# A change to a kernel

A Trainium2 kernel in raw Bass. Each change is traced through the code before it is run; then its result is given, and at the end why.

## The inputs

From the reference program:

~~~python
kernel_name = 'mk_macaron_d1_jaxref_r4_230e6f'
~~~

The reference program's inputs, by name, type and shape:

~~~text
L0_attn_X: float32 [1, 4096, 256]
L0_attn_Wq: float32 [256, 256]
L0_attn_Wk: float32 [256, 256]
L0_attn_Wv: float32 [256, 256]
L0_attn_Wo: float32 [256, 256]
L0_attn_We: float32 [32, 256]
L0_ffn_w_gate: float32 [704, 256]
L0_ffn_w_up: float32 [704, 256]
L0_ffn_w_down: float32 [256, 704]
~~~

## The kernel

This version passes the check below. Parts that the changes do not touch are left out, as marked.

~~~python
from contextlib import ExitStack, contextmanager
import numpy as np
import concourse.bass as bass
from concourse import mybir
F32 = mybir.dt.float32
F32R = mybir.dt.float32r
I32 = mybir.dt.int32
ALU = mybir.AluOpType
ACT = mybir.ActivationFunctionType
AX = mybir.AxisListType
P = 128
T = 4096
TT = T // P
D = 256
KD = D // P
H = 16
# ... lines 17 to 23 left out
QB = 512
NQB = T // QB
# ... lines 26 to 28 left out
HEADS = 2
STEPS = H // HEADS * NQB
# ... lines 31 to 56 left out
def has_next(b):
    return not isinstance(b, int) or b + 1 < NQB
# ... lines 59 to 71 left out
def weights_phase(nc, sem, weights, ident, x_all, x_in, stats, out_w):
    wg, wu, wd, wq, wk, wv, wo, we = weights
    with ExitStack() as ctx:
# ... lines 75 to 78 left out
        raw = [sb(f"raw{m}", [P, width]) for m, width in enumerate(WIDTH)]
        xn = [sb(f"w_xn{m}", [P, width]) for m, width in enumerate(WIDTH)]
        step_sb = [sb(f"w_step{m}", [P, width]) for m, width in enumerate(WIDTH)]
        scale_sb = [sb(f"w_scale{m}", [P, nb]) for m, nb in enumerate(NB)]
# ... lines 83 to 88 left out
        inv = [small_ps[:, n * 96:n * 96 + nb] for n, nb in enumerate(NB)]
# ... lines 90 to 95 left out
        X_LOADS = 4
# ... lines 97 to 102 left out
        for m, name in enumerate(["q", "k", "v", "o"]):
            turns = [(raw_attn[m][:, r, k * P:(k + 1) * P], P, k * D + r * P) for k in range(KD) for r in range(KD)]
            units.append((3 + m, turns, KD * D, out_w[name + "_hi"].rearrange("p a b -> p (a b)"), out_w[name + "_lo"].rearrange("p a b -> p (a b)")))
        turns = [(raw_e[:, k * P:(k + 1) * P], DE, k * DE) for k in range(KD)]
        units.append((7, turns, KD * DE, out_w["e_hi"][:, :, 0:DE], out_w["e_lo"][:, :, 0:DE]))
        def gate_up_units(m, tiles, col):
            for k in range(KD):
                turns = [(raw[m][:, t * D + k * P:t * D + (k + 1) * P], P, t * P) for t in range(tiles)]
                cols = slice(col, col + tiles * P)
                units.append((m, turns, tiles * P, out_w["gu_hi"][:, k, cols], out_w["gu_lo"][:, k, cols]))
        def down_units():
            for k in range(0, KI, 4):
                n = min(4, KI - k)
                turns = [(raw[2][:, r * IP + (k + j) * P:r * IP + (k + j + 1) * P], P, j * D + r * P) for j in range(n) for r in range(KD)]
                units.append((2, turns, n * D, out_w["d_hi"][:, k:k + n, :].rearrange("p a b -> p (a b)"), out_w["d_lo"][:, k:k + n, :].rearrange("p a b -> p (a b)")))
# ... lines 118 to 123 left out
        with nc.Block() as block:
            @block.sync
            def _(sp):
# ... lines 127 to 134 left out
                for c in range(X_LOADS):
                    tiles = slice(c * TT // X_LOADS, (c + 1) * TT // X_LOADS)
                    sp.dma_start(x_all[:, tiles, :], xv[:, tiles, :]).then_inc(x_loaded[c], 16)
            @block.gpsimd
            def _(pool):
                pool.memset(ident[:, :], 0.0).then_inc(ident_ready, 1)
                pool.wait_ge(ident_ready, 1)
                pool.affine_select(out=ident[:, :], in_=ident[:, :], compare_op=ALU.not_equal, fill=1.0,
                                   base=0, pattern=[[-1, P]], channel_multiplier=1).then_inc(ident_ready, 1)
# ... lines 144 to 162 left out
            def _(dve):
# ... lines 164 to 209 left out
            def _(pe):
                pe.wait_ge(ident_ready, 2)
                for u, (m, turns, *_) in enumerate(units):
                    if m < 2:
                        pe.wait_ge(w_back, m + 1)
                    elif m == 2:
# ... lines 216 to 224 left out
            def _(act):
                for m, w in enumerate([wq, wk, wv, wo]):
# ... lines 227 to 273 left out
def ffn_phase(nc, sem, tag, x_all, norm, ident, reload, w, out, saves, x_spill):
    stats, mean, var, tmp, rstd, root = norm
    with ExitStack() as ctx:
# ... lines 277 to 324 left out
        with nc.Block() as block:
            @block.sync
            def _(sp):
                if out is not None:
# ... lines 329 to 342 left out
            def _(pool):
# ... lines 344 to 366 left out
            def _(dve):
# ... lines 368 to 391 left out
                def statistics(t):
                    if out is None:
# ... lines 394 to 476 left out
                if out is None:
                    dve.wait_ge(stats_ready, TT)
            @block.scalar
            def _(act):
# ... lines 481 to 543 left out
            def _(pe):
# ... lines 545 to 561 left out
                def turn_h(t, n):
# ... lines 563 to 568 left out
                    elif not is_first(t):
# ... lines 570 to 582 left out
                if reload is not None:
# ... lines 584 to 620 left out
class Queries:
    COARSE = (3, 2)
    def __init__(self, sem, slots, late_slots, scratch):
        self.scratch = scratch
        take = iter([slots[:, n * QB:(n + 1) * QB] for n in range(slots.shape[1] // QB)] + late_slots)
        self.coarse = [[next(take) for _ in range(count)] for count in self.COARSE]
        self.cross = [next(take) for _ in range(2)]
# ... lines 628 to 631 left out
        self.coarse_loaded = [[sem(f"coarse_queries{head}_{n}") for n in range(count)] for head, count in enumerate(self.COARSE)]
        self.cross_loaded = [sem(f"cross_queries{n}") for n in range(2)]
        self.low_loaded = [[sem(f"low_queries{head}_{n}") for n in range(2)] for head in range(HEADS)]
# ... lines 635 to 651 left out
def head_of(s, head):
    return s // NQB * HEADS + head
def tokens(s):
    return slice(s % NQB * QB, (s % NQB + 1) * QB)
# ... lines 656 to 676 left out
def projection_phase(nc, sem, x_all, norm, ident, w, area, v_all, scratch, x_spilled, first, slots):
    stats, mean, var, tmp, rstd, root = norm
    with ExitStack() as ctx:
# ... lines 680 to 698 left out
        for b in range(NQB):
            OUT.append(OUT[-1] + len(PROD) + (len(V_BANKS) if b < NQB - KEPT else 0))
        def store(eng, b, slot, part):
            n, cols = b % 2, slice(b * QB, (b + 1) * QB)
            rows = (s_hi if part == "hi" else s_lo)[n][:, slot, :].bitcast(F32)
            if slot < 4:
                place = int((part == "lo") == (slot >= 2))
                dst = scratch["qk"[slot // 2]][slot % 2 * P:(slot % 2 + 1) * P, place, cols]
            else:
                place = int(part == "lo")
                dst, rows = scratch["c_key" if slot == 4 else "c_query"][place * DE:(place + 1) * DE, cols], rows[0:DE, :]
            eng.dma_start(dst, rows).then_inc(saved[n], 16)
        with nc.Block() as block:
            @block.gpsimd
            def _(pool):
                pool.memset(slots[:, :].bitcast(F32), 0.0).then_inc(slots_filled, 1)
                pool.memset(v_all[:, :, :, DK:DK + 1], 1.0).then_inc(slots_filled, 1)
            @block.sync
            def _(sp):
                def body(b, n):
                    for slot in range(NS):
                        sp.wait_ge(hi_ready, NS * b + slot + 1)
                        sp.wait_ge(lo_ready, NS * b + slot + 1)
                        if b < NQB - 1:
                            store(sp, b, slot, "hi")
                        store(sp, b, slot, "lo")
                def wait_for_block(b):
                    sp.wait_ge(saved[b % 2], 16 * SAVES * (b // 2 + 1))
                for b in range(NQB):
# ... lines 728 to 735 left out
                    elif b in (3, 5):
# ... lines 737 to 741 left out
                for n in range(2):
                    sp.wait_ge(saved[n], 16 * SAVES * NQB // 2)
                sp.wait_ge(x_spilled, 16 * TT)
            @block.vector
            def _(dve):
# ... lines 747 to 760 left out
                def body(b, n):
# ... lines 762 to 765 left out
                    for i, (bank, scale, slot) in enumerate(SPLITS):
# ... lines 767 to 769 left out
                        dve.scalar_tensor_tensor(out=s_lo[n][:, slot, :], in0=out_ps[:, bank, :], scalar=scale, in1=s_hi[n][:, slot, :].bitcast(F32),
# ... lines 771 to 773 left out
                for b in range(NQB):
                    body(b, b % 2)
            @block.scalar
            def _(act):
# ... lines 778 to 784 left out
                def body(b, n):
                    if b >= 2:
                        act.wait_ge(saved[n], 8 * SAVES * (b - n))
                    for i, (bank, scale, slot) in enumerate(SPLITS):
# ... lines 789 to 791 left out
                        if slot == 5:
                            act.wait_ge(lo_ready, NS * b + 5)
                        act.activation(s_hi[n][:, slot, :], out_ps[:, bank, :], ACT.Copy, scale=scale).then_inc(hi_ready, 1)
                        if b == NQB - 1:
                            act.wait_ge(hi_ready, NS * b + i + 1)
                            store(act, b, slot, "hi")
                    if b >= NQB - KEPT:
                        return
                    for v, bank in enumerate(V_BANKS):
                        act.wait_ge(out_ready, OUT[b] + len(PROD) + 1 + v)
                        for i in range(2):
                            last = act.activation(v_all[:, :, b * QT + 2 * v + i, 0:DK],
                                                  out_ps[:, bank, i * D:(i + 1) * D].rearrange("p (h i) -> p h i", h=H), ACT.Copy)
                        last.then_inc(v_copied, 1)
                x_hi(0, 0)
                for b in range(NQB):
                    body(b, b % 2)
            @block.tensor
            def _(pe):
                def turn(b):
                    pe.wait_ge(xh_ready, b + 1)
                    if not is_first(b):
                        pe.wait_ge(xlo_ready, b)
                    for k in range(KD):
                        for j in range(QT):
                            last = pe.transpose(xt_ps[:, k, j * P:(j + 1) * P], xh[:, j, k * P:(k + 1) * P], ident[:, :])
                    last.then_inc(xt_ready, 1)
                def body(b, n):
                    pe.wait_ge(xlo_ready, b + 1)
                    for name, col, bank in PROD:
                        if bank == NEXT_AFTER and has_next(b):
                            turn(b + 1)
                        if not is_first(b):
                            pe.wait_ge(lo_ready, NS * (b - 1) + SPLIT_BY[bank])
                            if bank == V_BANKS[1] and b <= NQB - KEPT:
                                pe.wait_ge(v_copied, 2 * b)
                        cols = slice(col, col + P)
                        for k in range(KD):
                            last = three_products(pe, out_ps[:, bank, :], w[name + "_hi"][:, k, cols], w[name + "_lo"][:, k, cols],
                                                  xt_hi[n][:, k, :], xt_lo[n][:, k, :], k == 0, k == KD - 1)
                        last.then_inc(out_ready, 1)
                    if b >= NQB - KEPT:
                        return
                    for v, bank in enumerate(V_BANKS):
                        if v == 1:
                            pe.wait_ge(lo_ready, NS * b + SPLIT_BY[bank])
                        for i in range(2):
                            tok = slice((2 * v + i) * P, (2 * v + i + 1) * P)
                            for k in range(KD):
                                last = three_products(pe, out_ps[:, bank, i * D:(i + 1) * D], xt_hi[n][:, k, tok], xt_lo[n][:, k, tok],
                                                      w["v_hi"][:, k, :], w["v_lo"][:, k, :], k == 0, k == KD - 1)
                        last.then_inc(out_ready, 1)
                keep_running(pe, out_ps[:, V_BANKS[0], :], area[:, 0:P], area[:, 0:512], 15)
                turn(0)
                keep_running(pe, out_ps[:, V_BANKS[0], :], area[:, 0:P], area[:, 0:512], 8)
                for b in range(NQB):
                    body(b, b % KEPT)
                keep_running(pe, out_ps[:, V_BANKS[0], :], area[:, 0:P], area[:, 0:512], 32)
COARSE = 3
RING = 8
PAIRS = KT // 2
# ... lines 853 to 863 stand in the diff
            for r in range(2):
                if pattern[r][k] == "C":
                    wave.append((r, None, "coarse", products[r], count))
# ... lines 867 to 877 stand in the diff
GROUP_SEGMENTS, TILES_ENDED = group_of_waves()
# ... lines 879 to 884 stand in the diff
LOW_ROWS = M_ROW + 1 + DK
KEY_PIECES = 5
class Sums:
    ROWS = DK + 1
    BOTH = 32 + DK + 1
    def __init__(self, nc, ctx, sem, inverses, at):
        sb = lambda name, shape: ctx.enter_context(nc.sbuf_tensor(name, shape, F32))
        self.at = at
        self.ot, self.half = sb("ot", [2 * 32 + self.BOTH, QB]), sb("half", [self.BOTH, QB])
        self.total = sb("total", [self.BOTH, QB])
        self.few, self.wide = sb("few", [HEADS * DK, QB // DK]), sb("wide", [32 + DK, QB])
        self.inverses = inverses
        self.ot_ready, self.moved, self.total_ready = sem("ot_ready"), sem("ot_moved"), sem("total_ready")
        self.few_loaded, self.inv_ready, self.inv_saved = sem("few_loaded"), sem("inv_ready"), sem("inv_saved")
        self.spread, self.result_ready, self.stored, self.late_stored = sem("spread"), sem("result_ready"), sem("stored"), sem("late_stored")
    def copy_sum(self, sp, s):
        sp.wait_ge(self.total_ready, s + 1)
        for head in range(HEADS):
            row = 32 * head + DK
            sp.dma_start(self.few[channels(head), :], self.total[row:row + 1, :]).then_inc(self.few_loaded, 16)
    def save_inverse(self, sp, s):
        sp.wait_ge(self.inv_ready, s + 1)
        sp.dma_start(self.inverses[bass.ds(s, 1), :].rearrange("s (p c) -> (s p) c", p=HEADS * DK), self.few[:, :]).then_inc(self.inv_saved, 16)
    def spread_inverse(self, sp, s):
        sp.wait_ge(self.inv_saved, 16 * (s + 1))
        for head in range(HEADS):
            sp.dma_start(self.wide[32 * head:32 * head + DK, :],
                         self.inverses[bass.ds(s, 1), head * QB:(head + 1) * QB].to_broadcast([DK, QB])).then_inc(self.spread, 16)
    def store(self, sp, s, stored):
        for head in range(HEADS):
            first = head_of(s, head) * DK % P
            sp.dma_start(self.at[first:first + DK, head_of(s, head) * DK // P, tokens(s)], self.wide[32 * head:32 * head + DK, :]).then_inc(stored, 16)
    def add_halves(self, eng, s):
        eng.wait_ge(self.ot_ready, s + 2)
        eng.tensor_copy(self.half[:, :], self.ot[2 * 32:2 * 32 + self.BOTH, :]).then_inc(self.moved, 1)
        eng.wait_ge(self.moved, s + 1)
        eng.tensor_tensor(self.total[:, :], self.ot[0:self.BOTH, :], self.half[:, :], ALU.add).then_inc(self.total_ready, 1)
    def invert(self, eng, s):
        eng.wait_ge(self.few_loaded, 16 * HEADS * (s + 1))
        eng.reciprocal(self.few[:, :], self.few[:, :]).then_inc(self.inv_ready, 1)
    def multiply(self, eng, s):
        eng.wait_ge(self.spread, 16 * HEADS * (s + 1))
        eng.tensor_tensor(self.wide[:, :], self.total[0:32 + DK, :], self.wide[:, :], ALU.mult).then_inc(self.result_ready, 1)
def attention_phase(nc, sem, ident, v_all, scratch, sums, first_keys, probs, reload, first, area, second_low, parts, w):
    with ExitStack() as ctx:
        sb = lambda name, shape, dt=F32: ctx.enter_context(nc.sbuf_tensor(name, shape, dt))
        key_a = [first_keys[0], sb("key_a1", [P, T // 2], F32R)]
        key_low = [[first_keys[1], sb("key_b1", [P, T // 2], F32R)], [second_low, sb("key_d1", [P, T // 2], F32R)]]
        key_c = area[:, 2 * QB:2 * QB + T // 2]
        queries = first.queries
        tops = [sb(f"tops{n}", [P, HEADS * QT, KB]) for n in range(2)]
        neg_max = [sb(f"neg_max{n}", [P, HEADS * QT], F32R) for n in range(2)]
        fine = [ctx.enter_context(nc.psum_tensor(f"fine{n}", [P, 2, QB], F32)) for n in range(2)]
        coarse = [ctx.enter_context(nc.psum_tensor(f"coarse{n}", [P, 512], F32)) for n in range(COARSE)]
        o_ps = ctx.enter_context(nc.psum_tensor("o_ps", [P, QB], F32))
        first_banks = [fine[0][:, 0, :]] + [bank[:, :] for bank in coarse]
        idle_banks = [fine[0][:, 1, :], fine[1][:, 0, :], fine[1][:, 1, :], o_ps[:, :]]
        v_banks = [fine[1][:, n, :] for n in range(2)]
# ... lines 943 to 951 left out
        m_loaded = [[sem(f"m_loaded{head}_{n}") for n in range(2)] for head in range(HEADS)]
        late_v, late_copied, part_ready = sem("late_v"), sem("late_copied"), sem("part_ready")
        table_loaded, negated = sem("table_loaded"), sem("negated")
        fine_ready, probs_ready, pv_done = sem("fine_ready"), sem("probs_ready"), sem("pv_done")
        coarse_ready, tops_ready, neg_ready = sem("coarse_ready"), sem("tops_ready"), sem("neg_ready")
        TILES = 2 * HEADS * PAIRS
        P_LEAD, V_LEAD = 2 * TILES_IN_GROUP, 4
        C_DMAS, K_DMAS, LOW_KEYS_DMAS, M_DMAS = [16 * 4, 16 * 2], 16 * 2, 16 * 8, 16 * 2 * QT
        LATE = KEPT * QT // 2
        LATE_BLOCKS = sorted(range(NQB - KEPT, NQB), key=lambda b: b % KEPT < IN_AT)
# ... lines 962 to 964 left out
        def steps(body):
            for s in range(STEPS):
                body(s, s % 2, s // NQB % 2)
        def coarse_bank(t, idx):
            return coarse[(UNITS * t + idx + 1) % COARSE][:, :]
        def of_unit(idx):
            head, rest = divmod(idx, QT * KB)
            return head, rest // KB
        def ring(g, slot):
            return (SLOTS * g + slot) % RING
        with nc.Block() as block:
            @block.gpsimd
            def _(pool):
# ... lines 978 to 980 left out
                        if n == 0 and head == 0:
                            pool.wait_ge(late_v, QT // 2)
                        for r in range(2):
                            link(pool.memset(key_low[head][n][half_rows(r, M_ROW, 1), :].bitcast(F32), 1.0))
                link(pool.memset(sums.wide[:, :], 0.0))
                def negate(s):
                    n = s % 2
                    pool.wait_ge(queries.low_loaded[0][n], queries.LOW_DMAS * (s // 2 + 1))
                    pool.wait_ge(m_loaded[0][n], M_DMAS * (s // 2 + 1))
                    both = slice(0, HALF + LOW_ROWS)
                    pool.tensor_scalar(queries.negated[n][both, :], queries.low[0][n][both, :].bitcast(F32), -1.0, 1.0, ALU.mult, ALU.mult).then_inc(negated, 1)
                pool.wait_ge(late_copied, LATE)
                negate(0)
                for s in range(STEPS):
                    if s > 0:
                        sums.add_halves(pool, s - 1)
                    if s + 1 < STEPS:
                        negate(s + 1)
                    if s > 0:
                        sums.multiply(pool, s - 1)
                pool.wait_ge(part_ready, KD)
                pool.tensor_tensor(parts[1], sums.at[:, :, tokens(0)], parts[0].bitcast(F32), ALU.subtract).then_inc(part_ready, 1)
            @block.sync
            def _(sp):
                def load_low_keys(n, pair, head, high):
                    for r in range(2):
                        rows = channels(pair * HEADS + head)
                        if high:
                            sp.dma_start(in_blocks(key_low[head][n][half_rows(r, M_ROW + 1, DK), :]), every_other(scratch["k"][rows, 0, :], r)).then_inc(low_keys_loaded[n], 16)
                        else:
                            sp.dma_start(in_blocks(key_low[head][n][half_rows(r, 0, M_ROW), :]),
                                         every_other(scratch["k"][rows].rearrange("d two t -> (d two) t"), r)).then_inc(low_keys_loaded[n], 16)
                def load_keys(n, pair):
                    rows = slice(pair * HEADS * DK, (pair + 1) * HEADS * DK)
                    for r in range(2):
                        sp.dma_start(in_blocks(key_a[n][half_rows(r, DE, HEADS * DK), :]), every_other(scratch["k"][rows, 0, :], r)).then_inc(k_loaded[n], 16)
                def load_max(s, head):
                    n = s % 2
                    sp.wait_ge(neg_ready, HEADS * s + head + 1)
                    with nc.allow_non_contiguous_dma(reason="the maxima lie one to a partition"):
                        for r in range(2):
                            for j in range(QT):
                                sp.dma_start(queries.low[head][n][half_rows(r, M_ROW, 1), j * P:(j + 1) * P].bitcast(F32),
                                             neg_max[n][:, head * QT + j:head * QT + j + 1].bitcast(F32)).then_inc(m_loaded[head][n], 16)
                for j in range(PIECES - 2, PIECES):
                    for r in range(2):
                        first.load_keys(sp, j, r)
                for head in range(HEADS):
                    queries.load_low(sp, 0, head)
                for high in range(2):
                    load_low_keys(0, 0, 1, high)
                sp.wait_ge(late_v, QT // 2)
                for high in range(2):
                    load_low_keys(0, 0, 0, high)
# ... lines 1035 to 1041 stand in the diff
                        if s > 0:
                            queries.load_cross(sp, s + 1)
                    if s + 2 < STEPS:
                        for head in range(HEADS):
                            queries.load_coarse(sp, s + 2, head)
                    if s + 1 < STEPS:
                        load_max(s + 1, 0)
                    if s > 0:
                        sums.copy_sum(sp, s - 1)
                        sums.save_inverse(sp, s - 1)
                        if s > 1:
                            sp.wait_ge(sums.stored, 16 * HEADS * (s - 1))
                        sums.spread_inverse(sp, s - 1)
                        sp.wait_ge(sums.result_ready, s)
                        sums.store(sp, s - 1, sums.stored)
                    pair, piece = divmod(s, NQB)
                    if pair + 1 < H // HEADS and piece < KEY_PIECES:
                        if piece < KEY_PIECES - 1:
                            load_low_keys((pair + 1) % 2, pair + 1, piece // 2, piece % 2)
                        else:
                            load_keys((pair + 1) % 2, pair + 1)
                    if s in (2, 3):
                        load_positions(sp, key_a[1], 0, 0, DE, s - 2, c_loaded[1])
                    if s + 1 < STEPS:
                        load_max(s + 1, 1)
                for s in range(STEPS):
                    step(s)
                    part = s - (STEPS - NQB + 1)
                    if 0 <= part < len(reload):
                        for dst, src, loaded in reload[part]:
                            sp.dma_start(dst, src).then_inc(loaded, 16)
            @block.tensor
            def _(pe):
                def first_scores(i):
                    for n in (i, i + 1):
                        if n >= len(first_banks):
                            pe.wait_ge(tops_ready, n - len(first_banks) + 1)
                    for n in (i, i + 1):
                        t, head, q, r, kb = prologue[n]
                        coarse_product(first_banks[n % len(first_banks)], t, head, q, r, kb).then_inc(coarse_ready, 1)
                def first_v(n):
                    b, two = LATE_BLOCKS[n // (QT // 2)], n % (QT // 2)
                    if n >= len(v_banks):
                        pe.wait_ge(late_copied, n - len(v_banks) + 1)
                    for i in range(2):
                        tok = slice((2 * two + i) * P, (2 * two + i + 1) * P)
                        for k in range(KD):
                            last = three_products(pe, v_banks[n % 2][:, i * D:(i + 1) * D], first.xt_hi[b % KEPT][:, k, tok], first.xt_lo[b % KEPT][:, k, tok],
                                                  w["v_hi"][:, k, :], w["v_lo"][:, k, :], k == 0, k == KD - 1)
                    last.then_inc(late_v, 1)
                def coarse_product(bank, t, head, q, r, kb):
                    rows = half_rows(r, 0, A_ROWS + head * DK)
                    return pe.matmul(bank, queries.coarse[head][t % queries.COARSE[head]][rows, q * P:(q + 1) * P],
                                     key_a[t // NQB % 2][rows, kb * 512:(kb + 1) * 512], start=True, stop=True)
                def wait_for_coarse_queries(t, head):
                    count = queries.COARSE[head]
                    pe.wait_ge(queries.coarse_loaded[head][t % count], queries.COARSE_DMAS * (t // count + 1))
                def wait_for_unit(t, idx):
                    if idx % (QT * KB) == 0:
                        wait_for_coarse_queries(t, idx // (QT * KB))
                    if idx == 0 and t % NQB == 0:
                        pair = t // NQB
                        if pair == 1:
                            pe.wait_ge(c_loaded[1], C_DMAS[1])
                        pe.wait_ge(k_loaded[pair % 2], K_DMAS * ((pair + 1) // 2))
                    pe.wait_ge(tops_ready, UNITS * t + idx - COARSE + 1)
                def score_chunk(s, half, kp, slot, pair, r, what, at):
                    cols = slice(pair * P, (pair + 1) * P)
                    if what == "low":
                        rows = half_rows(r, 0, M_ROW + 1)
                        keys, query = key_low[0][kp][rows, cols], queries.low[0][half][rows, :]
                    elif what == "keys":
                        rows = half_rows(r, 0, A_ROWS)
                        keys, query = key_a[kp][rows, cols], queries.coarse[0][s % queries.COARSE[0]][rows, :]
                    elif what == "cross":
                        rows = half_rows(r, 0, HALF)
                        keys, query = key_c[rows, cols], queries.cross[half][rows, :]
                    else:
# ... lines 1120 to 1127 stand in the diff
                        for head in range(HEADS):
                            kt, part = 2 * (2 * g + which) + r, HEADS * r + head
                            last = pe.matmul(o_ps[32 * part:32 * part + DK + 1, :], v_all[:, head_of(s, head), kt, :], probs[:, ring(g, HEADS * head + which), r, :],
                                             start=g == 0 and which == 0, stop=g == NG - 1 and which == 1)
                    last.then_inc(pv_done, 1)
                pe.sem_inc(pv_done, V_LEAD)
                for j in range(PIECES - 2):
                    pe.wait_ge(first.keys_loaded[j], first.KEY_DMAS)
                for t, head in ((0, 0), (0, 1), (1, 0)):
                    wait_for_coarse_queries(t, head)
                done = 0
                for i in range(0, UNITS + AHEAD, 2):
                    if i in FIRST_USE:
                        pe.wait_ge(first.keys_loaded[prologue[i][4]], first.KEY_DMAS)
                    first_scores(i)
                    if i // 2 in V_AFTER:
                        first_v(done)
                        done += 1
                    elif i // 2 > V_AFTER[-1]:
                        if i // 2 == V_AFTER[-1] + 1:
                            pe.wait_ge(late_copied, LATE)
                        for _ in range(PER_PAIR):
                            for quarter, bank in enumerate(idle_banks):
                                rows = slice(quarter * 32, (quarter + 1) * 32)
                                pe.matmul(bank, key_a[0][rows, 0:P], key_a[0][rows, 0:512], start=True, stop=True)
                pe.wait_ge(late_copied, LATE)
                pe.wait_ge(c_loaded[0], C_DMAS[0])
                pe.wait_ge(filled, 9)
                pe.wait_ge(tops_ready, FINE_FREE)
                def body(s, half, kp):
                    count = s // 2 + 1
                    pe.wait_ge(queries.cross_loaded[half], queries.CROSS_DMAS * count)
                    if s % NQB == 0:
                        pe.wait_ge(low_keys_loaded[kp], LOW_KEYS_DMAS * (s // NQB // 2 + 1))
                    for g in range(NG):
                        unit = AHEAD + UNITS_IN_GROUP * g
                        t = s + 1 if unit < UNITS else s + 2
                        for which, waves in enumerate(GROUP_SEGMENTS):
                            for wave in waves:
                                for r, slot, what, at, order in wave:
                                    if slot is None:
                                        if t < STEPS:
                                            idx = unit % UNITS + order
                                            wait_for_unit(t, idx)
# ... lines 1172 to 1180 stand in the diff
                                            pe.wait_ge(m_loaded[0][half], M_DMAS * count)
                                        elif what == "old":
                                            pe.wait_ge(negated, s + 1)
                                        elif what == "new":
                                            pe.wait_ge(queries.low_loaded[1][half], queries.LOW_DMAS * count)
                                            pe.wait_ge(m_loaded[1][half], M_DMAS * count)
                                    last = score_chunk(s, half, kp, slot, 2 * g + slot % 2, r, what, at)
                                    if at == len(PARTS[slot // HEADS]) - 1:
                                        last.then_inc(fine_ready, 1)
                            if g > 0:
                                times_v(s, g - 1, which)
# ... lines 1192 to 1202 stand in the diff
                        act.wait_ge(sums.total_ready, s)
                    act.activation(sums.ot[:, :], o_ps[0:2 * 32 + sums.BOTH, :], ACT.Copy).then_inc(sums.ot_ready, 1)
                def high_part(k):
                    act.wait_ge(sums.stored, 16 * HEADS * (STEPS - NQB + 1))
                    act.activation(parts[0][:, k, :], sums.at[:, k, tokens(0)], ACT.Copy).then_inc(part_ready, 1)
                def late_copy(n):
                    act.wait_ge(late_v, n + 1)
                    for i in range(2):
                        last = act.activation(v_all[:, :, LATE_BLOCKS[n // (QT // 2)] * QT + 2 * (n % (QT // 2)) + i, 0:DK],
                                              v_banks[n % 2][:, i * D:(i + 1) * D].rearrange("p (h i) -> p h i", h=H), ACT.Copy)
                    last.then_inc(late_copied, 1)
                for j in range(PIECES - 2, PIECES):
                    for r in range(2):
                        first.load_key_positions(act, j, r)
                for n in range(LATE):
                    late_copy(n)
                    if n < 2:
                        for r in range(2):
                            load_positions(act, key_c, n * DE, (1 - n) * DE, DE, r, c_loaded[0])
                    elif n == 2:
                        for s in range(2):
                            queries.load_cross(act, s)
                act.activation(sums.few[0:1, 0:1], ident[0:1, 0:1], ACT.Exp).then_inc(table_loaded, 1)
                act.wait_ge(table_loaded, 1)
                act.sem_inc(probs_ready, P_LEAD)
# ... lines 1228 to 1245 stand in the diff
                def reduce(t, idx):
                    if t < STEPS:
                        head, q = of_unit(idx)
                        dve.wait_ge(coarse_ready, UNITS * t + idx + 1)
                        dve.tensor_reduce(tops[t % 2][:, head * QT + q, idx % KB:idx % KB + 1], coarse_bank(t, idx), AX.X, ALU.max).then_inc(tops_ready, 1)
                def first_max(i):
                    t, head, q, r, kb = prologue[i]
                    dve.wait_ge(coarse_ready, i + 1)
                    dve.tensor_reduce(tops[t][:, head * QT + q, 2 * kb + r:2 * kb + r + 1], first_banks[i % len(first_banks)], AX.X, ALU.max).then_inc(tops_ready, 1)
                def max_rows(t, head, done):
                    if t < STEPS:
                        n, mine = t % 2, slice(head * QT, (head + 1) * QT)
                        dve.wait_ge(tops_ready, UNITS * t + done)
                        if t >= 2:
                            dve.wait_ge(m_loaded[head][n], M_DMAS * (t // 2))
                        dve.tensor_reduce(neg_max[n][:, mine], tops[n][:, mine, :], AX.X, ALU.max, negate=True).then_inc(neg_ready, 1)
                for i in range(UNITS + AHEAD):
                    first_max(i)
                    for head in range(HEADS):
                        if i == HEAD_DONE[head]:
                            max_rows(0, head, HEAD_DONE[head])
                def body(s, half, kp):
                    for idx in range(AHEAD, UNITS):
                        reduce(s + 1, idx)
                        if idx == QT * KB:
                            max_rows(s + 1, 0, QT * KB)
                        if idx == INVERT_AFTER and s > 0:
                            sums.invert(dve, s - 1)
                    for idx in range(AHEAD):
                        reduce(s + 2, idx)
                        if idx == 0:
                            max_rows(s + 1, 1, UNITS)
                steps(body)
def output_phase(nc, sem, x_all, norm, w, parts, reload, x_reload, sums, more):
    stats, at = norm[0], sums.at
    with ExitStack() as ctx:
        sb = lambda name, shape, dt=F32: ctx.enter_context(nc.sbuf_tensor(name, shape, dt))
        AT, Y = 4, 3
        at_hi, at_lo = [[sb(f"o_{part}{n}", [P, KD, QB], F32R) for n in range(AT)] for part in ("at_hi", "at_lo")]
        y_ps = [ctx.enter_context(nc.psum_tensor(f"o_y_ps{n}", [P, QT, D], F32)) for n in range(Y)]
        ahi_ready, alo_ready, y_ready, x_done, stats_done = sem("o_ahi_ready"), sem("o_alo_ready"), sem("o_y_ready"), sem("o_x_done"), sem("o_stats_done")
        LAST = STEPS - 1
        def low(eng, b):
            eng.wait_ge(ahi_ready, b)
            if b > AT:
                eng.wait_ge(y_ready, b - AT + 1)
            eng.tensor_tensor(at_lo[b % AT][:, :, :], at[:, :, tokens(b)], at_hi[b % AT][:, :, :].bitcast(F32), ALU.subtract).then_inc(alo_ready, 1)
        with nc.Block() as block:
            @block.sync
            def _(sp):
                sums.copy_sum(sp, LAST)
                sums.save_inverse(sp, LAST)
                sp.wait_ge(sums.stored, 16 * HEADS * LAST)
# ... lines 1299 to 1304 left out
            def _(act):
                act.wait_ge(sums.stored, 16 * HEADS * LAST)
                for b in range(1, NQB):
                    if b == NQB - 1:
# ... lines 1309 to 1311 left out
                    act.activation(at_hi[b % AT][:, :, :], at[:, :, tokens(b)], ACT.Copy).then_inc(ahi_ready, 1)
            @block.gpsimd
            def _(pool):
                pool.wait_ge(alo_ready, 1)
                pool.wait_ge(sums.total_ready, LAST + 1)
                for b in range(2, NQB):
                    low(pool, b)
            @block.tensor
            def _(pe):
                pe.wait_ge(*reload)
                for b in range(NQB):
# ... lines 1323 to 1334 left out
            def _(dve):
# ... lines 1336 to 1342 left out
                for b in range(NQB):
# ... lines 1344 to 1352 left out
                statistics(NQB - 1)
                dve.wait_ge(stats_done, TT)
def macaron_kernel(nc, x, wq, wk, wv, wo, we, w_gate, w_up, w_down, out):
    with ExitStack() as ctx:
        sem = lambda name: ctx.enter_context(nc.semaphore(name))
        def sbufs(stack, shapes):
            return {name: stack.enter_context(nc.sbuf_tensor(name, shape, dt)) for name, (shape, dt) in shapes.items()}
        FFN_W = {"gu_hi": ([P, KD, 2 * I], F32R), "gu_lo": ([P, KD, 2 * I], F32R), "d_hi": ([P, KI, D], F32R), "d_lo": ([P, KI, D], F32R)}
        OUT_W = {"o_hi": ([P, KD, D], F32R), "o_lo": ([P, KD, D], F32R)}
        ATTN_W = {f"{n}_{part}": ([P, KD, P if n == "e" else D], F32R) for n in "vqke" for part in ("hi", "lo")}
        dram = {name: nc.dram_tensor("saved_" + name, shape, F32, kind="Internal").ap() for name, (shape, dt) in {**FFN_W, **OUT_W}.items()}
        scratch = {name: nc.dram_tensor("scratch_" + name, [rows, T], F32, kind="Internal").ap()
                   for name, rows in [("c_key", 2 * DE), ("c_query", 2 * DE)]} | {n: nc.dram_tensor("scratch_" + n, [D, 2, T], F32, kind="Internal").ap() for n in "qk"} | {"inv_sums": nc.dram_tensor("scratch_inv_sums", [STEPS, HEADS * QB], F32, kind="Internal").ap()}
# ... lines 1366 to 1388 left out
        early_sb = sbufs(ctx, {"key_a0": ([P, T // 2], F32R), "slots": ([P, 10 * QB], F32R), "turned_x": ([P, IN_AT * 2 * KD * QB], F32R), "key_b0": ([P, T // 2], F32R)})
        queries = Queries(sem, early_sb["slots"], [area[:, cols] for cols in SLOTS_IN_AREA], scratch)
        first = First(sem, early_sb["key_a0"], queries, (early_sb["turned_x"], early_sb["key_b0"]), scratch)
        projection_phase(nc, sem, x_all, norm, ident, w, area, v_all, scratch, x_spilled, first, early_sb["slots"])
        at = early_sb["turned_x"][:, :].bitcast(F32).rearrange("p (k t) -> p k t", k=KD)
        both = ctx.enter_context(ExitStack())
        sums = Sums(nc, both, sem, scratch["inv_sums"], at)
        first_keys = [early_sb["key_a0"], early_sb["key_b0"]]
        again, early = {}, []
        for keys, part in zip(first_keys, ("hi", "lo")):
            cols = 0
            for n, (shape, dt), loaded in (("d_" + part, FFN_W["d_" + part], ffn_reload), ("o_" + part, OUT_W["o_" + part], o_reload)):
                again[n] = keys[:, cols:cols + shape[1] * shape[2]].rearrange("p (a b) -> p a b", a=shape[1])
                early.append((again[n].bitcast(F32), dram[n], loaded))
                cols += shape[1] * shape[2]
        probs = x_all[:, :, :].rearrange("p t d -> p (t d)").rearrange("p (i r q) -> p i r q", r=2, q=QB)
# ... lines 1405 to 1410 left out
        attention_phase(nc, sem, ident, v_all, scratch, sums, first_keys, probs, reload, first, area, second_low, parts, w)
        again.update({n: home[:, 0:KD * 2 * I].rearrange("p (a b) -> p a b", a=KD) for n, home in (("gu_hi", early_sb["slots"]), ("gu_lo", area))})
# ... lines 1413 to 1416 left out
def kernel(**inputs):
# ... lines 1418 to 1421 left out
    for name in INS:
        a = np.ascontiguousarray(inputs[name])
        arrays[f"in_{name}"] = a
        args.append(nc.dram_tensor(f"in_{name}", a.shape, mybir.dt.from_np(a.dtype), kind="ExternalInput").ap())
    args.append(nc.dram_tensor("out_x", (1, T, D), F32, kind="ExternalOutput").ap())
    macaron_kernel(nc, *args)
    return run_bass_kernel_spmd(nc, [arrays], core_ids=[0]).results[0]["out_x"]
~~~

## The check

Each version is built for the chip and then run in the instruction-level simulator with its race detector on. The run must end, and the outputs must be finite and agree with the reference within bounds. A version can fail by a data race, a semaphore race, a deadlock, NaN or inf, wrong values, a read of memory that it has not written, or a refusal by the build. The simulator fills memory that was never written with NaN and refuses most reads of bytes that still belong to an earlier tile.

## Change 1, to the kernel above

~~~diff
--- before.py
+++ after.py
@@ -853,11 +853,13 @@
 NG = PAIRS // 2
 UNITS = HEADS * QT * KB
 AHEAD = 16
-SEGMENTS = [("CffffffC", "fCfffffC"), ("CfCfff", "CffffC")]
+SEGMENTS = [("CfffffC", "ffffCfC"), ("CfffffC", "fCfCfff")]
+TILES_OF_SEGMENT = [(0, 3), (2, 1)]
 PARTS = [["keys", "cross", "low"], ["old", "new"]]
 def group_of_waves():
     segments, ended, products, count = [], [], [0, 0], 0
-    for head, pattern in enumerate(SEGMENTS):
+    for tiles, pattern in zip(TILES_OF_SEGMENT, SEGMENTS):
+        todo = [(slot, at) for slot in tiles for at in range(len(PARTS[slot // HEADS]))]
         waves, chunks = [], [0, 0]
         for k in range(max(len(half) for half in pattern)):
             wave = []
@@ -867,11 +869,11 @@
                     products[r] += 1
                     count += 1
                 else:
-                    which, at = divmod(chunks[r], len(PARTS[head]))
-                    wave.append((r, HEADS * head + which, PARTS[head][at], at, None))
+                    slot, at = todo[chunks[r]]
+                    wave.append((r, slot, PARTS[slot // HEADS][at], at, None))
                     chunks[r] += 1
             wave.sort(key=lambda item: item[1] is None or item[3] == 0)
-            ended += [(slot, r) for r, slot, what, at, order in wave if slot is not None and at == len(PARTS[head]) - 1]
+            ended += [(slot, r) for r, slot, what, at, order in wave if slot is not None and at == len(PARTS[slot // HEADS]) - 1]
             waves.append(wave)
         segments.append(waves)
     return segments, ended
@@ -879,6 +881,15 @@
 UNITS_IN_GROUP = sum(half.count("C") for pattern in SEGMENTS for half in pattern)
 SLOTS = 2 * HEADS
 TILES_IN_GROUP = 2 * SLOTS
+GROUP_BEFORE = 3
+def tiles_until(group, slot, r):
+    if group == NG * STEPS:
+        return TILES_IN_GROUP * group - 2 + [half for s, half in TILES_ENDED if s == slot].index(r) + 1
+    e = TILES_ENDED.index((slot, r))
+    missing = 2 if group > 0 else sum(s == GROUP_BEFORE for s, _ in TILES_ENDED[:e + 1])
+    return TILES_IN_GROUP * group + e + 1 - missing
+def tiles_of_slots(group, slots):
+    return max(tiles_until(group, slot, r) for slot, r in TILES_ENDED if slot in slots)
 INVERT_AFTER = 50
 A_ROWS = DE + DK
 M_ROW = 2 * DK
@@ -1035,7 +1046,8 @@
                 for head in range(HEADS):
                     load_max(0, head)
                 def step(s):
-                    sp.wait_ge(probs_ready, P_LEAD + TILES * s)
+                    if s > 0:
+                        sp.wait_ge(probs_ready, P_LEAD + tiles_of_slots(NG * s, [GROUP_BEFORE]))
                     if s + 1 < STEPS:
                         for head in range(HEADS):
                             queries.load_low(sp, s + 1, head)
@@ -1120,8 +1132,16 @@
                         rows = half_rows(r, 0, LOW_ROWS)
                         keys, query = (key_low[0][kp][rows, cols], queries.negated[half][rows, :]) if what == "old" else (key_low[1][kp][rows, cols], queries.low[1][half][rows, :])
                     return pe.matmul(fine[slot % 2][:, r, :], keys, query, start=what == "keys", stop=what in ("low", "new"), skip_group_check=what in PARTS[1])
+                def second_of_before(group, r, what, at):
+                    if at == 0:
+                        pe.wait_ge(probs_ready, P_LEAD + tiles_until(group - 1, 1, r))
+                    s, g = divmod(group - 1, NG)
+                    last = score_chunk(s, s % 2, s // NQB % 2, GROUP_BEFORE, 2 * g + 1, r, what, at)
+                    if at == len(PARTS[1]) - 1:
+                        last.then_inc(fine_ready, 1)
                 def times_v(s, g, which):
-                    pe.wait_ge(probs_ready, P_LEAD + TILES * s + TILES_IN_GROUP * (g + 1))
+                    group = NG * s + g
+                    pe.wait_ge(probs_ready, P_LEAD + (tiles_of_slots(group, [0, 2]) if which == 0 else tiles_of_slots(group + 1, [GROUP_BEFORE])))
                     if g == 0 and which == 0:
                         pe.wait_ge(sums.ot_ready, s + 1)
                     for r in range(2):
@@ -1172,9 +1192,17 @@
                                             head, q = of_unit(idx)
                                             coarse_product(coarse_bank(t, idx), t, head, q, r, at).then_inc(coarse_ready, 1)
                                         continue
-                                    if at == 0:
-                                        earlier = TILES_ENDED.index(((slot - 2) % SLOTS, r)) + 1 - (TILES_IN_GROUP if slot < 2 else 0)
-                                        pe.wait_ge(probs_ready, P_LEAD + TILES * s + TILES_IN_GROUP * g + earlier)
+                                    group = NG * s + g
+                                    if slot == GROUP_BEFORE:
+                                        if group > 0:
+                                            second_of_before(group, r, what, at)
+                                        continue
+                                    if at == 0 and slot == 0 and group > 0:
+                                        pe.wait_ge(probs_ready, P_LEAD + tiles_until(group - 1, 2, r))
+                                    elif at == 0 and slot == 2:
+                                        pe.wait_ge(probs_ready, P_LEAD + tiles_until(group, 0, r))
+                                    elif at == 0 and slot == 1 and group > 0:
+                                        pe.wait_ge(probs_ready, P_LEAD + tiles_until(group, GROUP_BEFORE, r))
                                     if g == 0 and slot % 2 == 0:
                                         if what == "low":
                                             pe.wait_ge(queries.low_loaded[0][half], queries.LOW_DMAS * count)
@@ -1192,11 +1220,17 @@
                             elif s > 0:
                                 times_v(s - 1, NG - 1, which)
                 steps(body)
+                for at, what in enumerate(PARTS[1]):
+                    for r in range(2):
+                        second_of_before(NG * STEPS, r, what, at)
                 for which in range(2):
                     times_v(STEPS - 1, NG - 1, which)
                 keep_running(pe, coarse[0][:, :], key_a[1][half_rows(0, 0, A_ROWS), 0:P], key_a[1][half_rows(0, 0, A_ROWS), 0:512], 10)
             @block.scalar
             def _(act):
+                def exp_of_tile(group, slot, r):
+                    act.wait_ge(fine_ready, tiles_until(group, slot, r))
+                    act.activation(probs[:, ring(group - (slot == GROUP_BEFORE), slot), r, :], fine[slot % 2][:, r, :], ACT.Exp).then_inc(probs_ready, 1)
                 def take_sums(s):
                     act.wait_ge(pv_done, V_LEAD + 2 * NG * (s + 1))
                     if s > 0:
@@ -1228,18 +1262,24 @@
                 act.sem_inc(sums.ot_ready, 1)
                 def body(s, half, kp):
                     for g in range(NG):
-                        started = set()
+                        started, group = set(), NG * s + g
                         for e, (slot, r) in enumerate(TILES_ENDED):
+                            if slot == GROUP_BEFORE:
+                                if group > 0:
+                                    exp_of_tile(group, slot, r)
+                                continue
                             if slot < 2 and slot not in started:
-                                act.wait_ge(pv_done, 2 * (NG * s + g) + slot + 1)
+                                act.wait_ge(pv_done, 2 * group + slot + 1)
                                 started.add(slot)
-                            act.wait_ge(fine_ready, TILES * s + TILES_IN_GROUP * g + e + 1)
-                            act.activation(probs[:, ring(g, slot), r, :], fine[slot % 2][:, r, :], ACT.Exp).then_inc(probs_ready, 1)
+                            exp_of_tile(group, slot, r)
                             if g == 0 and e == TILES_IN_GROUP - 1 and s > 0:
                                 take_sums(s - 1)
                             if s == STEPS - 1 and g == 1 and e % SLOTS == SLOTS - 1:
                                 high_part(e // SLOTS)
                 steps(body)
+                for slot, r in TILES_ENDED:
+                    if slot == GROUP_BEFORE:
+                        exp_of_tile(NG * STEPS, slot, r)
                 take_sums(STEPS - 1)
             @block.vector
             def _(dve):
~~~

### Trace

1. The diff, hunk by hunk.
 - SEGMENTS get new patterns; TILES_OF_SEGMENT = [(0,3),(2,1)] says which slots each segment computes; `group_of_waves` uses a todo list.
 - `tiles_until` and `tiles_of_slots` map (group, slot, half) to tile counts; slot 3 (GROUP_BEFORE) is one group late.
 - sp `step`: the probs_ready wait changes and vanishes for s = 0.
 - pe: `second_of_before`, new times_v waits, new per-slot waits, a tail after `steps(body)`.
 - act: `exp_of_tile`, skip for group 0, a tail. Touched: `fine[0..1]`, `probs` ring, fine_ready, probs_ready, pv_done.

2. Waves by hand. PARTS[0] has 3 parts, PARTS[1] has 2. Segment 0 todo: (0,keys),(0,cross),(0,low),(3,old),(3,new). "CfffffC" has 5 f, "ffffCfC" has 5 f. Segment 1 todo: (2,keys),(2,cross),(2,low),(1,old),(1,new); "CfffffC" 5 f and "fCfCfff" 5 f. C count: 2+2+2+2 = 8. The old patterns gave "CffffffC" 2, "fCfffffC" 2, "CfCfff" 2, "CffffC" 2, also 8. UNITS_IN_GROUP is unchanged. Coarse order: wave by wave, r=0 then r=1. Segment 0: k0 r0 C order 0; k4 r1 C order 1; k6 r0 order 2, r1 order 3. `products[r]` per half: r0 0,1; r1 0,1; segment 1: k0 r0 (product 2, order 4), k1 r1 (2, order 5), k3 r1 (3, order 6), k6 r0 (3, order 7).

3. Does the product index still fit the coarse unit? In `idx = unit % UNITS + order`, `order` is the order within the group; `of_unit(idx)` gives q = rest // KB. KB is in omitted lines, but eight units per group and `tops[..., 4]`-style columns are consistent with KT/2*P = 2048 columns = 4 kb per half, so KB = 8, and a group is one q. Each half has kb 0..3 once. `reduce` writes column idx % KB, in issue order. Closed. The wave sort puts slot None and at==0 last: the key is `item[1] is None or item[3] == 0`, stable, so coarse issue order follows count only if no two coarse products in a wave swap; they are stable. Closed.

4. TILES_ENDED. Segment 0: r0 chars k0 C, k1 keys0, k2 cross0, k3 low0 (end (0,0)), k4 old3, k5 new3 (end (3,0)). r1: k0 keys, k1 cross, k2 low (end (0,1)), k3 old3, k4 C, k5 new3 (end (3,1)). Order: (0,1),(0,0), then k5: (3,0),(3,1). Segment 1: r0 k1..k3 slot 2 end k3; k4 old1, k5 new1. r1: k0 keys2, k2 cross2, k4 low2 end, k5 old1, k6 new1. Order: (2,0),(2,1),(1,0),(1,1). TILES_ENDED = [(0,1),(0,0),(3,0),(3,1),(2,0),(2,1),(1,0),(1,1)]. No slot None enters it.

5. `tiles_until`. Group 0: missing counts slot-3 entries through e: (0,1)=1, (0,0)=2, (2,0)=3, (2,1)=4, (1,0)=5, (1,1)=6. Group 1: e+1-2+8: (0,1)=7, (0,0)=8, (3,0)=9, (3,1)=10, (2,0)=11 ... (1,1)=14. Group NG*STEPS = N: 8N-2+1, +2 = 8N. Last group N-1: (1,1) = 8(N-1)+8-2 = 8N-2. Counts are contiguous. Tail on pe: `for at, what` then r, ends r0, r1, index gives 1, 2, and TILES_ENDED's slot-3 order is (3,0),(3,1). Closed.

6. Bank meaning: `fine[slot % 2][:, r, :]`; slots 0 and 2 share fine[0], slots 1 and 3 share fine[1]. Order on fine[1] half r: slot 3 of group-1 (in segment 0), then slot 1 of group, then slot 3 of group in group+1. Waits: slot 3 waits `tiles_until(group-1, 1, r)`: for group 1, (1,r) of group 0 = 5 or 6. Slot 1 waits `tiles_until(group, 3, r)`. Slot 0 waits for slot 2 of group-1, slot 2 for slot 0. Group 0 slot 1 has no wait: fine[1] was used before by v_banks, and `pe.wait_ge(late_copied, LATE)` covers that; also idle_banks matmuls by PE itself. Slot 0 of group 0 needs first_banks[0] = fine[0][:,0,:] read by dve: `tops_ready, FINE_FREE` stands before body. For (2,r) in group 0 with tiles_until(0,0,r) waits on act reading. Closed.

7. start flags: `start=what == "keys"` with slot 1 and 3 starting on "old", which passes start=False? Line shown: `start=what == "keys", stop=..., skip_group_check=what in PARTS[1]`. So head 1 starts no group; "old" accumulates over the bank. What design is this? "negated" query times old keys removes head 0's own terms from the same bank: head 1's score is accumulated upon head 0's result: "old" subtracts head 0's part, "new" adds head 1's. So slot 2 sits on slot 0's bank (slot-2 modulo), fine[slot%2]: slots 0,1 head 0 with even and odd pair; slots 2,3 head 1.

8. Here slots 0 and 1 use PARTS[0] (slot//HEADS = 0) and slots 2,3 use PARTS[1]. Step 2's todo is therefore wrong for slots 3 and 2/1: segment 0 is slot 0 (keys, cross, low) and slot 3 (old, new), 5 f, right; segment 1 is slot 2 (old, new), then slot 1 (keys, cross, low), also 5 f. Redo: r0 of segment 1: k1 old2, k2 new2 end, k3 keys1, k4 cross1, k5 low1 end. r1: k0 old2, k2 new2 end, k4 keys1, k5 cross1, k6 low1 end. TILES_ENDED's tail is (2,0),(2,1) in wave k2, with order after sort: both at=1, r0 then r1; then (1,0),(1,1). The list of step 4 stands.

9. Bank sequence under that meaning: fine[0]: slot 0 (keys start) then slot 2 on top, same group. fine[1]: slot 1 of group g, then slot 3 of group g computed in group g+1's segment 0 before slot 1 of g+1. Slot 2 waits for exp of slot 0 half r, slot 0 waits for slot 2 of the last group, slot 1 waits for slot 3 (of group-1, emitted in this group), slot 3 waits for slot 1 of group-1. Each read-modify order is guarded. PSUM banks are per half ([P,2,QB] fp32 is 2 KiB per half), so halves do not collide; the Trainium skill's bank rule on PSUM is met by probs_ready increments attached to the activation.

10. Can pe and act deadlock? ACT order in group g: (0,1),(0,0),(3,0),(3,1),(2,0),(2,1),(1,0),(1,1); fine_ready increments by PE in the same order, as ended follows the sorted wave. Wave k5 of segment 0: r0 new3, r1 new3, order kept. PE waits (0,r) of the same group before slot 2: earlier tiles. pv_done: slot 0 of group waits 2*group+1, with P V_LEAD 4: times_v halves through group-2 first half (4+2(group-2)+1 = 2*group+1). Slot 1 waits 2*group+2, the second half of group-2.

11. Ring: SLOTS*g+slot mod 8 with g = group index; in `exp_of_tile` the group passed is global, so 4*group+slot mod 8, parity of NG (PAIRS//2 = 8) keeps it equal to per-step g. Slot 3 writes ring(group-1, 3). times_v(g, which) reads rings 2*head+which: which 0 reads slots 0,2; which 1 reads slots 1,3. Slot 0 and 2 of group overwrite group-2's: pv_done 2*group+1 suffices. Slots 1: 2*group+2. Slot 3 of group-1, written in group, replaces group-3's, freed by group-3's second half, count 4+2(group-2) = 2*group, below the 2*group+1 already waited. Closed.

12. times_v waits: called in group g iteration for group-1. which 0: max over slots 0,2 of group-1. which 1: tiles_until(group,3,·) for group-1+1, emitted in the current group's segment 0; times_v which 1 comes after segment 1. Act can reach (3,1) of this group: needs (0,·) with pv_done 2*group+1 = first half of group-2, done. Act (1,·) needs second half of group-2, done in group-1's iteration. No cycle. take_sums(s-1) at g==0, e==7 waits pv_done 4+2*NG*s, i.e. all of step s-1, whose last half is issued after segment 1 of group NG*s and needs only slot 3's exp. PE segment 1 waits do not need act beyond e=5. Closed. times_v g==0 which 0 of step s waits ot_ready s+1: take_sums(s-1) raises ot_ready, with the initial 1, to s+1; emitted in group 1 of step s. Closed.

13. sp `step(s)`: what does the wait protect? It permits overwriting low[·][(s+1)%2] and cross(s+1), coarse(s+2), key_low. Old value: P_LEAD+8*NG*s, all tiles through step s-1. New: tiles_of_slots(NG*s,[3]) = 8*NG*s+2, (3,1) of the first group of step s, which is the last use of step s-1's low[1], negated and key_low. s=0 needs none, as nothing preceded. But load_coarse(0+2): slot 2 of coarse[0] (COARSE 3) is fresh; coarse[1] has 2 slots, (s+2)%2 = s%2 is step s's. At s = 0, coarse[1][0] is read by the prologue products of t=0 head 1. Old wait at s=0: P_LEAD, raised by act's `sem_inc(probs_ready, P_LEAD)` after all late_copy.

14. Does anything else order the s=0 load_coarse(2, head 1) against prologue reads of coarse[1][0]? Just before, `load_max(0, head)` waits neg_ready 2, and max_rows(0,1) runs only after HEAD_DONE[1] tops, i.e. every t=0 head 1 product reduced, reads done. Head 1 of coarse[1] at step t is used by coarse_product only (score_chunk uses coarse[0]). So the read is ordered. low(1): slot 1 fresh. The queries slots in the `slots`/area scratch: "late_slots" could alias, and area holds key_c (2*QB onward) and w. SLOTS_IN_AREA and the turned_x/late v weights are omitted; the low slots of step 1 and coarse of step 2 may lie where first.* or weights w still are read by late V products. The removed wait implied late_copied LATE, so this is the risky spot. `load_cross` for s=0,1 is issued by act at n == 2, and key_c at n<2 already overwrites area during the late copies, and first_v reads turned_x and w. xt_hi lives in turned_x and key_b0, not slots. The sp prologue also does load_low(0) before late_v, so slots are already in use; and load_max(0,1) waits for almost the whole prologue.

15. `negate(s+1)` on pool rewrites queries.negated[(s+1)%2] while slot 3 of step s-1 (same parity) still reads negated in step s's first group. Its order: in loop s, `add_halves(s-1)` waits ot_ready s+1, raised by take_sums(s-1), after all P·V of step s-1, after its slot 3 exp. Closed; at s=0 negate(1) touches a buffer that no step has used. load_max(s+1) writes low[·][(s+1)%2] row M_ROW after load_low, in sp order after step's wait. Closed.

16. second_of_before at a step border: group NG*s uses `s-1`, its parity and pair kp. low[1][half] of s-1 was waited as "new"? The wait `elif what == "new"` under `g == 0 and slot % 2 == 0` fires with slot 2 in step s-1, so holds. `negated` likewise. load_low_keys(pair+1) at piece 0 (s = 8k): writes key_low[0][(pair+1)%2], last read by pair-1, last slot 3 at group NG*s: guarded by the wait of step 13. load_coarse(s+2) head 0 at step s writes coarse[0][(s+2)%3] = s-1's slot; slot 1's "keys" of s-1 is done. `x` row cross[half] likewise. load_positions at s=2,3 touch key_a[1], not yet read. Closed.

17. End: tail of pe, reload at s in the last block writes through `reload[part]` for part 0.. = steps STEPS-7 onward; early parts go to key_a0/key_b0 of pair 6, while the last pair 7 uses kp 1. Part 0 is s = STEPS-7, after pair 6's last slot 3 in group NG*(STEPS-8). Closed. The high_part trigger: s last, g==1, e%4==3: e=3 is (3,1), and group>0 there `continue`s before the `high_part` line. With TILES_ENDED index 3 = (3,1), e=3 is skipped, and only e=7 calls high_part(1). high_part(0) never runs. part_ready is then short: pool waits `part_ready, KD` = 2.

18. Test this: the loop body is `if slot == GROUP_BEFORE: if group > 0: exp_of_tile(...); continue`. The `continue` is indented under the outer if, so it runs for all groups. e=3 requires TILES_ENDED[3] = (3,1). Recheck segment 0: wave k5 = r0 char 'f' ("CfffffC"[5]='f', chunk 4 = new) and r1 "ffffCfC"[5]='f', chunk 4 = new. So both end in wave 5 and e=2,3 are slot 3. The call is lost.

19. Consequence: `part_ready` gets 1 from high_part(1); pool's `pool.wait_ge(part_ready, KD)` with KD = 256//128 = 2 needs 2. The only other shown increment is pool's own, after the wait. parts[0][:,0,:] is never written. Pool stalls for ever, so the Block for attention does not end.

20. Forecast: the bank, ring and count protocol holds; the skipped `high_part(0)` is certain on every schedule and leaves Pool waiting at value 1 for 2. A hang is expected, ahead of any wrong value from the unwritten half of parts[0].

Verdict before the run: it deadlocks (chance of passing: 4 in 100).

### Result

The version deadlocked.

~~~text
DeadlockException: Deadlock detected!
simulate(): machine quiescent with 6 timeline(s) still parked — deadlock:
  Core 0: PL waits for an instruction of its own.
  The program has branches, so an instruction said to be still to come may never run.
  Core 0: PL is stuck at I-3693 (TensorTensor, kernel.py:1013): part_ready (Sem213) is 1 and must be >= 2. PL I-3693 (TensorTensor, kernel.py:1013) would add 1, but PL is stuck at it.
  Core 0: ACT is stuck at I-53996 (EventSemaphore, just before kernel.py:1352): barrier_Pool_Activation_PE_DVE_SP_release (Sem97) is 0 and must be >= 1. PL I-54005 (EventSemaphore, just before kernel.py:1332) would add 4, but comes 4 instructions after I-3693, where PL is stuck; 2 more instructions would add to it.
  Core 0: DVE is stuck at I-54000 (EventSemaphore, just before kernel.py:930): barrier_Pool_Activation_PE_DVE_SP_release (Sem97) is 0 and must be >= 1. PL I-54005 (EventSemaphore, just before kernel.py:1332) would add 4, but comes 4 instructions after I-3693, where PL is stuck; 2 more instructions would add to it.
  Core 0: SP is stuck at I-54002 (EventSemaphore, just before kernel.py:915): barrier_Pool_Activation_PE_DVE_SP_release (Sem97) is 0 and must be >= 1. PL I-54005 (EventSemaphore, just before kernel.py:1332) would add 4, but comes 4 instructions after I-3693, where PL is stuck; 2 more instructions would add to it.
  ... the rest is left out
~~~

## Trying a fix

Steps 17 to 19 found this: I-3693 is Pool's subtraction, stuck with part_ready at 1 of KD = 2. The barrier waits of ACT, DVE and SP only follow from it. Only group 0 may skip a GROUP_BEFORE tile; later ones must still reach the `high_part` test.

~~~diff
--- before.py
+++ after.py
@@ -1265,7 +1265,5 @@
                         started, group = set(), NG * s + g
                         for e, (slot, r) in enumerate(TILES_ENDED):
-                            if slot == GROUP_BEFORE:
-                                if group > 0:
-                                    exp_of_tile(group, slot, r)
+                            if slot == GROUP_BEFORE and group == 0:
                                 continue
                             if slot < 2 and slot not in started:
~~~

Slot 3 now falls through to the same `exp_of_tile`; the slot < 2 wait ignores it, and `take_sums` still fires only at e = 7. In the last step, g = 1, e = 3 and e = 7 raise part_ready to 2. The old stored count was met long before, so no cycle arises. What remains is the unprinted home of parts[0], whose first half is written now for the first time in this version, and values that the hang kept from comparison. Chance of passing: 88 in 100.

The patched version passed the check.

The run confirms the cause: Pool's wait is met, and the outputs agree in the simulator; the patched version was not run on a chip. The patch cures the fault. It gives up no overlap and no part of the change. The `high_part` trigger could instead have moved to two entries that `continue` never skipped.

## Why change 1 failed

The deciding rule is arithmetic on the printed code: a wait for more increments than are ever issued cannot end. Before the change the activation loop had no `continue`, so each of its entries reached the `high_part` test and both calls were made. A chip would hang too, by that arithmetic; not run.

The trace in hindsight. The forecast of the trace was right, and by the real cause: steps 17 to 19 decide the case and hold.

Step 2 is false in "(2,keys),(2,cross),(2,low),(1,old),(1,new)": by `PARTS[slot // HEADS]` it is (2,old), (2,new), (1,keys), (1,cross), (1,low). Step 4 repeats this in "slot 2 end k3" and "k4 low2 end": both halves of slot 2 end in wave 2. Step 7 opens with the same slip, "slot 1 and 3 starting on "old"": slot 1 starts on "keys", and slots 2 and 3 start on "old". Step 8 corrects all three, though slot 3, which it first lists as wrong, was right in step 2; the TILES_ENDED list stands.

Step 3 infers KB = 8, whose own line is left out, and step 14 rests on left-out lines such as HEAD_DONE and SLOTS_IN_AREA. Step 14's doubt about the wait removed for s = 0 names no second fault; the patched version keeps that removal and passes, which settles it for the simulator only.

To carry over. When a loop over a reordered schedule gains a `continue`, list each side action below it that is triggered by the loop index, and check which entry now sits at that index. Then count the increments that each waiter still receives.
